# A change to a kernel

A Trainium2 kernel in raw Bass for eight cores. Each change is traced through the code before it is run; then its result is given, and at the end why.

## The inputs

From the reference program:

~~~python
kernel_name = 'mk_recurrent_d2_jaxref_r8_0ba7a1'
~~~

The reference program's inputs, by name, type and shape, before any split over the cores:

~~~text
L0_attn_x: float32 [4, 256, 512]
L0_attn_wq: float32 [512, 512]
L0_attn_wk: float32 [512, 512]
L0_attn_wv: float32 [512, 512]
L0_attn_wo: float32 [512, 512]
L0_ffn_gate_w: float32 [8, 512]
L0_ffn_gate_b: float32 [8]
L0_ffn_expert_w: float32 [8, 512, 512]
L0_ffn_expert_b: float32 [8, 512]
L1_attn_w_qkv: float32 [768, 512]
L1_attn_b_qkv: float32 [768]
L1_attn_w_dense: float32 [512, 512]
L1_attn_b_dense: float32 [512]
L1_ffn_router_w: float32 [4, 512]
L1_ffn_A: float32 [4, 16, 512]
L1_ffn_B: float32 [4, 512, 16]
~~~

## The kernel

This version passes the check below. Parts that the changes do not touch are left out, as marked.

~~~python
from collections import namedtuple
from contextlib import ExitStack
import numpy as np
import concourse.bass as bass
from concourse import mybir
from concourse.alu_op_type import AluOpType as ALU
F32 = mybir.dt.float32
F16 = mybir.dt.float16
BF16 = mybir.dt.bfloat16
U32 = mybir.dt.uint32
ACT = mybir.ActivationFunctionType
AX = mybir.AxisListType
CORES = 8
BATCH, SEQ, C = 4, 256, 512
P = 128
TILES = SEQ // P
CH = C // P
QT = (TILES, 1)
HEADS, HD = 32, 16
KV_HEADS = 8
GROUP = 4
PAIRS = GROUP // 2
GROUPS = HEADS // GROUP
BLK = 64
MAXROW = 3 * HD
FLAG = MAXROW + 2
BIG = 32768.0
VW = 2 * HD + 1
EXPERTS = 8
# ... lines 30 to 39 left out
LATE = W_QKV0 // 512
UNITS = EXPERTS + 1
ROUTER_AT = EXPERTS
A_AT = EXPERTS + LORA
W_SMALL = A_AT + LORA * RANK
# ... lines 45 to 50 left out
def build(nc, a):
    ctx = ExitStack()
    with ctx:
# ... lines 54 to 57 left out
        w_all = sb("w_all", [P, EXPERTS, 2, CH, 512], F16)
# ... lines 59 to 71 left out
        identb = sb("identb", [P, P], BF16)
        ones = sb("ones", [P, P], F16)
        upper = sb("upper", [P, P], F16)
        mask_qk = sb("mask_qk", [P, P], BF16)
        mask_kq = sb("mask_kq", [P, P], BF16)
# ... lines 77 to 86 left out
        xT = sb("xT", [P, 2, CH, SEQ], F16)
        xT_at = nc.sbuf_base - 2 * CH * SEQ * 2
        xs = [[nc.alloc_sbuf_tensor_at(f"xs{i}{c}", [P, SEQ], F16, offset=xT_at + 2 * SEQ * (CH * i + c)) for c in range(CH)] for i in range(2)]
        x_nat = ffn[:].rearrange("p t n -> p (t n)").bitcast(F16).rearrange("p (i t n) -> p i t n", i=2, t=TILES)
        aT = [sb(f"aT{l}", [P, 2, CH, P * QT[l]], F16) for l in range(2)]
        qs = [sb(f"qs{l}", [P, QT[l], HEADS, BLK], F16) for l in range(2)]
        ks0, ks1 = sb("ks0", [P, TILES, HEADS, BLK], F16), sb("ks1", [P, TILES, KV_HEADS, 2, BLK], F16)
        ks = [ks0[:], ks1[:].rearrange("p t h r k -> p t (h r) k")]
        y_split = ks0[:].rearrange("p t h k -> p (t h k)")[:, 0:2 * TILES * C].rearrange("p (i t n) -> p i t n", i=2, t=TILES)
# ... lines 96 to 102 stand in the diff
        rot, cosx = p32, p32[:, W_QKV1:2 * W_QKV1]
        p_his = sb("p_his", [P, 2, 3 * 512], F16)
        p_hi = [p_his[:, i, :] for i in range(2)]
        x32T = p_his[:].rearrange("p i n -> p (i n)").bitcast(F32)[:, 0:CH * SEQ].rearrange("p (c n) -> p c n", c=CH)
        p_lo = sb("p_lo", [P, 3 * 512], F16)
        perm = p_lo[:, 0:TILES * SEQ].rearrange("p (t n) -> p t n", t=TILES)
        iota = p_lo[:, TILES * SEQ:(TILES + 1) * SEQ]
        permT = sb("permT", [P, TILES, SEQ], F16)
        recip = sb("recip", [P, TILES, GROUP])
        attn = [sb(f"attn{l}", [P, QT[l], P]) for l in range(2)]
        logits = [sb(f"logits{l}", [P, QT[l], 8]) for l in range(2)]
        top = [sb(f"top{l}", [P, QT[l], 8]) for l in range(2)]
        top_at = [sb(f"top_at{l}", [P, QT[l], 8], U32) for l in range(2)]
        top_f = [sb(f"top_f{l}", [P, QT[l], 2]) for l in range(2)]
        chosen = sb("chosen", [P, TILES, EXPERTS], F16)
        below = sb("below", [P, TILES, EXPERTS], F16)
        place = sb("place", [P, TILES, EXPERTS])
        slot_of = sb("slot_of", [P, TILES])
        early = sb("early", [P, EXPERTS])
        first = sb("first", [P, 1], mybir.dt.int32)
        twice = sb("twice", [P, EXPERTS])
        apart = sb("apart", [P, EXPERTS])
        mine = sb("mine", [P, UNITS])
        chosenT = sb("chosenT", [EXPERTS, SEQ], F16)
# ... lines 127 to 135 left out
        psBW = ps("psBW", [P, 4, 512])
        psB, psW = psBW[:, 0:3, :], psBW[:, 3, :]
        psS = ps("psS", [P, 2, 512])
        psT = ps("psT", [P, 512])
        psO = ps("psO", [P, 512])
        tT = psT[:, :].bitcast(F16)
        o_ps = psO[:, 0:TILES * GROUP * (HD + 1)].rearrange("p (t h v) -> p t h v", t=TILES, h=GROUP)
        both = """x_in xn bn mv var rstd xt_ps xt_hi xt_lo proj small rope v_hi v_lo qk_hi qk_again qk_lo cleared logits top top_at top_f
            attn at_ps at_hi at_lo out th gated weighed"""
        one = """const x_32 x_out w_hi w_lo ones made masks rot cosx swap flags
# ... lines 146 to 152 stand in the diff
        pieces, until = [], {}
        def block_of(e):
            return (e + LATE) % EXPERTS
        def weight(name, dst, src, at, width):
            step = SLOT // width
            for c in range(0, CH, step):
                pieces.append((dst[:, :, c:c + step, at:at + width], src[c // step]))
            until[name] = len(pieces)
        def small_weight(name, dst, src):
            pieces.append((dst, src))
            until[name] = len(pieces)
        for part in range(3):
            weight(f"qkv0_{part}", w_all[:, part], a["w_qkv0"][part], 0, 512)
# ... lines 166 to 168 left out
        for e in range(EXPERTS):
            weight(f"exp{e}", w_all[:, block_of(e)], a["w_exp"][e], 0, 512)
# ... lines 171 to 176 left out
        def piece(i):
            dst, src = pieces[i]
# ... lines 179 to 199 left out
        def stacked(l, part, lo, hi):
            src = heads(rot, lo, hi)
# ... lines 202 to 211 left out
        def score_banks(l):
            return 3 if l == 0 else 2
# ... lines 214 to 232 left out
        def banked(jobs, order):
            out, i = [], 0
            for x in jobs:
# ... lines 236 to 241 left out
                if x[0] == "gather":
                    out.append(((3, 5)[x[1]], *x))
                    continue
                out.append((order[i % len(order)], *x))
# ... lines 246 to 256 left out
        K_AT = PAIRS * SEQ
        def turned_queries(l):
            w = P * QT[l]
            return tT[:, 0:PAIRS * w].rearrange("p (j n) -> p j n", j=PAIRS)
        def turned_chunk(l):
            return psW[:, 0:P * TILES] if l == 0 else psT[:, K_AT // 2:K_AT // 2 + P * QT[l]]
# ... lines 263 to 269 stand in the diff
        def exact_place(x):
            at, w = (0, 3 * 512) if x.layer == 0 else (2 * 512 * (x.group % 2), 2 * 512)
            return p32[:, at:at + w]
        def high_place(x):
            if x.layer == 1 and x.group % 3 == 2:
                return kT[1][:].rearrange("p j r n -> p (j r n)")
            return p_hi[x.group % (2, 3)[x.layer]][:, 0:512 * score_banks(x.layer)]
        def last_in_high_place(x):
            return x.n - 1 if x.layer == 0 or x.group < 2 else x.n - 2
        def low_place(x):
            if x.layer == 0 and x.group % 2 == 1:
                return w_o1[:].rearrange("p i c n -> p (i c n)")[:, 0:3 * 512]
            if x.group % 2 == 0:
                return p_lo[:, 0:512 * score_banks(x.layer)]
            return kT[0][:].rearrange("p j r n -> p (j r n)")
        SHARED = (GROUPS - 1, TILES * GROUPS - 1)
        def low_share(x):
            w = 512 * score_banks(x.layer)
            return w if x.n not in SHARED else w // 2
        def last_low(x):
            return max(x.n - 1, 0) if x.layer == 0 else max(GROUPS, x.n - 1)
# ... lines 291 to 308 left out
        @block.gpsimd
        def _(pool):
            pool.memset(minus_half[:], -0.5).then_inc(s["masks"], 1)
            pool.memset(mask_qk[:], 0.0).then_inc(s["masks"], 1)
            pool.memset(mask_kq[:], 0.0).then_inc(s["masks"], 1)
            pool.wait_ge(s["masks"], 3)
            pool.affine_select(out=mask_qk[:], in_=mask_qk[:], compare_op=ALU.is_ge, fill=NEG, base=0,
                               pattern=[[-1, P]], channel_multiplier=1).then_inc(s["masks"], 1)
            pool.affine_select(out=mask_kq[:], in_=mask_kq[:], compare_op=ALU.is_ge, fill=NEG, base=0,
                               pattern=[[1, P]], channel_multiplier=-1).then_inc(s["masks"], 1)
            def clear(l):
                for t in range(TILES):
                    pool.memset(ks[l][:, t, :, MAXROW:FLAG], 1.0)
                    last = pool.memset(ks[l][:, t, :, FLAG + 1:BLK], 0.0)
                for t in range(QT[l]):
# ... lines 324 to 332 stand in the diff
            pool.wait_ge(s["upper"], 1)
            pool.affine_select(out=upper[:], in_=upper[:], compare_op=ALU.is_gt, fill=0.0, base=0,
                               pattern=[[1, P]], channel_multiplier=-1).then_inc(s["upper"], 1)
            def rms(l, lo, hi, count):
                pool.wait_ge(s[f"var{l}"], count)
                pool.tensor_tensor(rstd[:, lo:hi], var_eps[:, lo:hi], minus_half[:, lo:hi], ALU.pow).then_inc(s[f"rstd{l}"], 1)
            def job(_, kind, *at):
# ... lines 340 to 342 left out
                elif kind == "stack":
                    l, t, part = at
                    if l == 0:
                        m = number0(t, part)
                        lo, hi = 512 * m, 512 * (m + 1)
                    else:
                        m, lo, hi = PROJ1[t, part]
                    pool.wait_ge(s[f"qk_hi{l}"], m + 1)
                    dst, src, low = stacks(l, t, part), stacked(l, part, lo, hi), (2 if part == 1 else 1) * HD
                    pool.tensor_tensor(dst[..., low:low + HD], src, dst[..., 0:HD], ALU.subtract).then_inc(s[f"qk_lo{l}"], 1)
# ... lines 353 to 359 left out
            def run0(these):
                pool.wait_ge(s["gather"], 2)
# ... lines 362 to 368 stand in the diff
            for t in range(TILES):
                rms(0, t, t + 1, t + 1)
            clear(1)
            program(job, run0, run1)
        @block.scalar
        def _(act):
            so_far = Pieces()
            def split(up_to):
                for i in so_far.until(up_to):
                    act.wait_ge(*staged(i))
                    if i == until[f"exp{EXPERTS - LATE - 1}"]:
                        act.wait_ge(s["v_ps"], TILES)
                    dst, src = piece(i)
                    act.activation(dst[:, 0], src, ACT.Copy, scale=WS).then_inc(s["w_hi"], 1)
            def job(bank, kind, *at):
                ps = bank_of[bank]
                half = ps.bitcast(F16)
                if kind in ("weights", "high"):
                    split(*at)
                elif kind == "turn":
                    l, t = at
                    act.wait_ge(s[f"xt_ps{l}"], done(l, t))
                    if l == 0:
                        act.activation(x32T[:, :, t * P:(t + 1) * P], ps.rearrange("p (c n) -> p c n", c=CH),
                                       ACT.Copy, scale=XS * WS).then_inc(s["x_32"], 1)
                    act.activation(xT[:, 0, :, t * P:(t + 1) * P], ps.rearrange("p (c n) -> p c n", c=CH),
                                   ACT.Copy, scale=XS).then_inc(s[f"xt_hi{l}"], 1)
                elif kind == "proj":
                    l, t, part = at
                    if l == 0 and part < 2:
# ... lines 399 to 404 left out
                        act.activation(dst2[:, :, 1], src2[:, :, 0], ACT.Copy, scale=rope0[:, t, 2:3]).then_inc(s["rot"], 1)
                    elif l == 0:
                        act.wait_ge(s["v_ps"], t + 1)
                        act.activation(vs[0][:, t, :, 0:HD], heads(ps, 0, 512), ACT.Copy, scale=OUT).then_inc(s["v_hi0"], 1)
                    elif part == 1:
                        act.wait_ge(s["proj1"], PROJ1[t, part][0] + 1)
                        act.activation(vs[1][:, t, :, 0:HD], heads(ps, 128, 256), ACT.Copy, scale=OUT).then_inc(s["v_hi1"], 1)
                elif kind == "stack":
                    l, t, part = at
                    if l == 0:
                        m = number0(t, part)
                        lo, hi = 512 * m, 512 * (m + 1)
                    else:
                        m, lo, hi = PROJ1[t, part]
                    dst = stacks(l, t, part)
                    act.wait_ge(s[f"rope{l}"], m + 1)
                    act.activation(dst[..., 0:HD], stacked(l, part, lo, hi), ACT.Copy).then_inc(s[f"qk_hi{l}"], 1)
                    j = 1 if part == 1 else 2
                    act.activation(dst[..., j * HD:(j + 1) * HD], stacked(l, part, lo, hi), ACT.Copy).then_inc(s[f"qk_again{l}"], 1)
                elif kind == "natural":
                    act.wait_ge(s["xn0"], TILES)
                    act.activation(x_nat[:, 0], xn[:], ACT.Copy, scale=XS).then_inc(s["nat_hi"], 1)
                elif kind == "gather" and at[0] == 0:
                    act.wait_ge(s["gather"], 1)
                    for c in range(CH):
                        last = act.activation(xs[0][c][:], psBW[:, c // 2, SEQ * (c % 2):SEQ * (c % 2 + 1)], ACT.Copy)
                    last.then_inc(s["xs_hi"], 1)
                elif kind == "chosen":
                    act.wait_ge(s["chosen_T"], 1)
                    act.activation(permT[:], half[:, 0:TILES * SEQ].rearrange("p (t n) -> p t n", t=TILES), ACT.Copy, scale=XS * WS).then_inc(s["permT"], 1)
                    act.activation(chosenT[:], half[0:EXPERTS, TILES * SEQ:(TILES + 1) * SEQ], ACT.Copy, scale=XS).then_inc(s["chosenT"], 1)
                elif kind == "split_y":
                    t, = at
                    act.wait_ge(s["mixed"], UNITS - 1 + t)
                    act.activation(y_split[:, 0, t, :], ffn[:, t, :], ACT.Copy, scale=OUT).then_inc(s["y_hi"], 1)
# ... lines 440 to 446 left out
                elif kind == "queries" and at[0] == 0:
                    act.wait_ge(s["queries1"], 1)
                    act.activation(qT1[:, 0:GROUPS // 2, :, :], half.rearrange("p (g j n) -> p g j n", j=PAIRS, n=P),
# ... lines 450 to 458 stand in the diff
                elif kind == "delta":
                    act.wait_ge(s["delta"], 1)
                    act.activation(th[:, 1, :], ps, ACT.Tanh, scale=0.5 * OUT).then_inc(s["th1"], 1)
            def turned(x):
                act.wait_ge(s["t1"], x.n + 1)
                act.activation(qT[x.group % 2][:], turned_queries(x.layer), ACT.Copy).then_inc(s["q_t"], 1)
            def with_maxima(x):
                act.wait_ge(s["t2"], x.n + 1)
                act.activation(qmT[:, :, 0:P * QT[x.layer]], turned_queries(x.layer), ACT.Copy).then_inc(s["qm_t"], 1)
            def softmax(x, part):
                n, w = x.n, score_banks(x.layer)
                scale = HD ** -0.5 if x.layer == 0 else 1.0 / HD
                src = scores_place(x).rearrange("p a n -> p (a n)")
                if part == 0:
# ... lines 473 to 475 left out
                    act.activation(high_place(x), src, ACT.Exp, scale=scale).then_inc(s["p_hi"], 1)
                else:
# ... lines 478 to 481 left out
                    act.activation(exact_place(x), src, ACT.Exp, scale=scale).then_inc(s["p32"], 1)
            def chunk_hi(x):
                l, c = x.layer, x.group // 2
                act.wait_ge(s[f"at_ps{l}"], c + 1)
                act.activation(aT[l][:, 0, c, :], turned_chunk(l), ACT.Copy, scale=XS).then_inc(s[f"at_hi{l}"], 1)
# ... lines 487 to 528 left out
        def _(dve):
# ... lines 530 to 533 left out
            def split(up_to):
                for i in so_far.until(up_to):
                    dst, src = piece(i)
# ... lines 537 to 541 left out
            def norm_var(l, lo, hi, count):
# ... lines 543 to 546 left out
                dve.tensor_scalar(var_eps[:, lo:hi], mv[:, lo:hi, 1], EPS, None, ALU.add).then_inc(s[f"var{l}"], 1)
# ... lines 548 to 551 left out
            def largest(l):
                wait_alone(f"logits{l}", QT[l])
                for t in range(QT[l]):
                    dve.max(top[l][:, t, :], logits[l][:, t, :]).then_inc(s[f"top{l}"], 1)
                wait_alone(f"top{l}", QT[l])
                for t in range(QT[l]):
                    dve.max_index(top_at[l][:, t, :], top[l][:, t, :], logits[l][:, t, :]).then_inc(s[f"top_at{l}"], 1)
                dve.wait_ge(s[f"top_at{l}"], QT[l])
# ... lines 560 to 565 left out
            def choose():
                largest(0)
                dve.wait_ge(s["top_f0"], 1)
                for t in range(TILES):
                    dve.tensor_scalar(chosen[:, t, :], iota8, top_f[0][:, t, 0:1], None, ALU.is_equal)
                    last = dve.tensor_scalar(below[:, t, :], iota8, top_f[0][:, t, 0:1], None, ALU.is_gt)
                last.then_inc(s["chosen"], 1)
            def slots_of(ps):
                dve.wait_ge(s["ranks"], 1)
                rank, start = ps[:, 0:TILES * EXPERTS].rearrange("p (t e) -> p t e", t=TILES), ps[:, TILES * EXPERTS:(TILES + 1) * EXPERTS]
                dve.tensor_tensor(place[:], rank, chosen[:], ALU.mult).then_inc(s["place"], 1)
                dve.tensor_scalar(early[:], start, XS * P, None, ALU.is_lt).then_inc(s["early"], 1)
                dve.wait_ge(s["place"], 1)
                dve.tensor_reduce(slot_of[:], place[:], AX.X, ALU.add).then_inc(s["slot_of"], 1)
                dve.wait_ge(s["early"], 1)
                with nc.allow_low_precision(reason="a whole number up to 8"):
                    dve.tensor_reduce(first[:], early[:], AX.X, ALU.add).then_inc(s["first"], 1)
                dve.wait_ge(s["slot_of"], 1)
                for t in range(TILES):
                    last = dve.tensor_scalar(perm[:, t, :], iota, slot_of[:, t:t + 1], None, ALU.is_equal)
                last.then_inc(s["perm"], 1)
# ... lines 587 to 606 left out
            def gates():
# ... lines 608 to 620 left out
                dve.tensor_tensor(each, each, r_gate[:].unsqueeze(2).broadcast_to([P, LORA, RANK]), ALU.mult).then_inc(s["mid"], 1)
# ... lines 622 to 634 left out
            def job(bank, kind, *at):
# ... lines 636 to 661 left out
                elif kind == "gather" and at[0] == 1:
                    dve.wait_ge(s["gather"], 2)
                    for c in range(CH):
                        last = dve.tensor_copy(xs[1][c][:], psBW[:, 2 + c // 2, SEQ * (c % 2):SEQ * (c % 2 + 1)])
                    last.then_inc(s["xs_lo"], 1)
# ... lines 667 to 677 left out
                elif kind == "proj":
                    l, t, part = at
                    if l == 0 and part < 2:
                        m = number0(t, part)
                        dst = rot[:, 512 * m:512 * (m + 1)]
# ... lines 683 to 685 left out
                    if l == 1:
                        n_h, half = KV_HEADS if part == 1 else HEADS // 2, HD // 2
                        w = HD * n_h
                        m, at_lo, at_hi = PROJ1[t, part]
                        dst = heads(rot, at_lo, at_hi)
# ... lines 691 to 693 left out
                        for lo in (0, half):
                            hi = half - lo
# ... lines 696 to 698 left out
                        dve.tensor_tensor(heads(cosx, at_lo, at_hi), heads(ps, 0, w),
                                          cos1[:, t, :].unsqueeze(1).broadcast_to([P, n_h, HD]), ALU.mult).then_inc(s["cosx"], 1)
# ... lines 701 to 704 left out
                    if part == (2, 1)[l]:
                        lo, hi = (0, 512) if l == 0 else (128, 256)
# ... lines 707 to 709 left out
                elif kind == "expert":
                    u, = at
                    dve.wait_ge(s["expert"], u + 1)
# ... lines 713 to 717 left out
                    dst = ffn[:].rearrange("p t n -> p (t n)")[:, bass.ds(in_second(u) * (C // EXPERTS), C)] if u < EXPERTS else ffn[:, 1, :]
# ... lines 719 to 738 left out
                elif kind == "queries" and at[0] == 1:
                    dve.wait_ge(s["queries1"], 2)
                    dve.tensor_copy(qT1[:, GROUPS // 2:GROUPS, :, :],
                                    ps.bitcast(F16).rearrange("p (g j n) -> p g j n", j=PAIRS, n=P)).then_inc(s["q_in"], 1)
# ... lines 743 to 751 stand in the diff
                                             op0=ALU.add, op1=ALU.mult).then_inc(s["gated1"], 1)
                elif kind == "out1":
                    dve.wait_ge(s["gated1"], 1)
# ... lines 755 to 758 left out
                    dve.wait_ge(s["weighed1"], 1)
                    dve.tensor_tensor(result, result, x0[:, 1, :], ALU.add).then_inc(s["final"], 1)
            def k_turned(x):
# ... lines 762 to 780 stand in the diff
                w = QT[l]
                if n:
# ... lines 783 to 788 left out
                at = GROUP * HD * (g % 2)
                dst = attn[l][:, :, at:at + GROUP * HD].rearrange("p t (h d) -> p t h d", d=HD)
                dve.tensor_tensor(dst, o_ps[:, 0:w, :, 0:HD], recip[:, 0:w].unsqueeze(3).broadcast_to([P, w, GROUP, HD]),
                                  ALU.mult).then_inc(s[f"attn{l}"], 1)
            def low_rest(x):
                lo, hi = low_share(x), 512 * score_banks(x.layer)
                dve.wait_ge(s["p32"], x.n + 1)
                dve.wait_ge(s["pv"], last_low(x))
                dve.tensor_tensor(low_place(x)[:, lo:hi], exact_place(x)[:, lo:hi], high_place(x)[:, lo:hi],
                                  ALU.subtract).then_inc(s["p_lo_rest"], 1)
            def chunk_lo(x):
                l, c = x.layer, x.group // 2
# ... lines 801 to 805 left out
                return (EXPERTS - loaded[0] + u) & EXPERTS
            def run0(these):
# ... lines 808 to 825 stand in the diff
                        k_turned(these[k + 2])
                    split(split_by[2 * k + 2])
                    job(0, "expert", k)
# ... lines 829 to 832 left out
                job(7, "expert", EXPERTS)
# ... lines 834 to 837 left out
            def run1(these):
                maxima(these[0])
                for k in range(GROUPS + 1):
                    if k + 1 < GROUPS:
                        maxima(these[k + 1])
# ... lines 843 to 851 left out
                            job(*x)
                outputs(these[GROUPS - 1])
# ... lines 854 to 862 stand in the diff
            dve.memset(ones[:], XS).then_inc(s["ones"], 1)
            for t in range(TILES):
# ... lines 865 to 869 left out
            dve.tensor_copy(identb[:], ident32).then_inc(s["made"], 1)
            program(job, run0, run1)
        @block.tensor
        def _(pe):
            def keep_warm(out, n):
                for _ in range(n):
                    pe.matmul(out, ones[:], ones[:].unsqueeze(1).broadcast_to([P, GROUP, P]), start=True, stop=True)
# ... lines 877 to 880 left out
            def product(out, lhs, t, w, lo, start=True, part=(0, STEPS)):
                at = slice(t * P, (t + 1) * P)
# ... lines 883 to 905 left out
            def turn_q(x):
                q, g, w = qs[x.layer], x.group, QT[x.layer]
                for j in range(PAIRS):
                    for t in range(w):
                        h = GROUP * g + 2 * j
                        at = (j * w + t) * P
                        last = pe.transpose(tT[:, at:at + P], q[:, t, h:h + 2, :].rearrange("p h k -> p (h k)"), ident16[:])
                return last
            def turn_qk(x):
                g, n = x.group, x.n
# ... lines 916 to 923 left out
                for t in range(TILES):
                    for j in range(PAIRS):
                        at, h = K_AT + j * SEQ + t * P, GROUP * g + 2 * j
                        last = pe.transpose(tT[:, at:at + P], ks0[:, t, h:h + 2, :].rearrange("p h k -> p (h k)"), ident16[:])
                last.then_inc(s["t1"], 1)
            def scores(x, lo=0, hi=3):
                l, k, n = x
                used = maxima_before(n)
                if l == 0:
# ... lines 933 to 959 stand in the diff
                if n:
                    pe.wait_ge(s["p32"], last_in_place(x))
# ... lines 962 to 987 stand in the diff
                pe.wait_ge(s["p_lo"], n + 1)
                if low_share(x) < 512 * score_banks(l):
# ... lines 990 to 992 left out
                free(6)
                if n:
                    pe.wait_ge(s[f"attn{(n - 1) // GROUPS}"], (n - 1) % GROUPS + 1)
                for h in range(GROUP):
                    v = GROUP * g + h if l == 0 else g
                    for i in range(QT[l]):
# ... lines 999 to 1007 stand in the diff
                                      skip_group_check=True)
                            last = pe.matmul(o_ps[:, i, h, :], low_place(x)[:, at:at + P], vs[l][:, kt, v, 0:HD + 1], start=False,
                                             stop=kt == t, skip_group_check=True)
                last.then_inc(s["pv"], 1)
            def turn_chunk(x):
                l, g, _ = x
                if l == 0:
                    free(0)
# ... lines 1016 to 1019 left out
                for t in range(QT[l]):
                    last_ = pe.transpose(turned_chunk(l)[:, t * P:(t + 1) * P], attn[l][:, t, :], ident32)
                last_.then_inc(s[f"at_ps{l}"], 1)
            def taken(kind, *at):
# ... lines 1024 to 1029 left out
                    if l == 1:
                        return s["rope1"], PROJ1[t, part][0] + 1
                    return (s["v_lo0"], t + 1) if part == 2 else (s["rope0"], number0(t, part) + 1)
# ... lines 1033 to 1039 stand in the diff
                    return s["gated0"], done(1, at[0])
                if kind == "ranks":
                    return s["perm"], 1
# ... lines 1043 to 1048 left out
            def free(bank):
                if bank in held:
                    pe.wait_ge(*held.pop(bank))
            def job(bank, kind, *at, lo=0, hi=STEPS):
                if not on_pe((kind, *at)):
                    return
                ps = bank_of[bank]
                half = ps.bitcast(F16)
                if lo == 0 and kind != "out0_rest":
                    free(bank)
                if hi == STEPS and kind not in ("out0", "keep_warm"):
                    held[bank] = taken(kind, *at)
# ... lines 1061 to 1069 left out
                elif kind == "small":
# ... lines 1071 to 1073 left out
                    for i in range(QT[l]):
                        width = EXPERTS if l == 0 else W_SMALL - ROUTER_AT
# ... lines 1076 to 1129 left out
                elif kind == "expert":
# ... lines 1131 to 1135 left out
                    unit_product(ps, u).then_inc(s["expert"], 1)
# ... lines 1137 to 1150 left out
                elif kind == "out0":
# ... lines 1152 to 1154 left out
                    pe.wait_ge(s["s_max"], maxima_before(GROUPS))
# ... lines 1156 to 1162 left out
                elif kind == "queries":
# ... lines 1164 to 1170 left out
                    last_.then_inc(s["queries1"], 1)
                elif kind == "keys":
# ... lines 1173 to 1179 left out
                    last_.then_inc(s["keys1"], 1)
                elif kind == "mid":
                    pe.wait_ge(s["mid_lo"], 1)
                    pe.wait_ge(s["p32"], TILES * GROUPS - 1)
                    pe.transpose(half[:, 0:P], mid16[:].rearrange("p a n -> p (a n)"), ident16[:]).then_inc(s["mid_ps"], 1)
                elif kind == "delta":
                    pe.wait_ge(s["w_lo"], halves(N))
                    pe.wait_ge(s["s_max"], maxima_before(TILES * GROUPS))
# ... lines 1188 to 1191 left out
                elif kind == "out1":
                    pe.wait_ge(s["at_lo1"], hi // 3)
                    last_ = product(ps, aT[1], 0, w_o1, 0, start=False, part=(lo, hi))
                    if hi == STEPS:
                        last_.then_inc(s["out1"], 1)
            loaded = []
            def run0(these):
                turn_qk(these[0])
                for x in banked(lead, (2,)):
# ... lines 1201 to 1224 stand in the diff
                job(7, "expert", EXPERTS)
                values(these[GROUPS - 1])
                job(out0_bank(1), "out0", 1)
                turn_chunk(these[GROUPS - 1])
                job(y_bank(1), "y", 1)
            def run1(these):
                pe.wait_ge(s["at_lo0"], CH)
                scores(these[0])
# ... lines 1233 to 1240 stand in the diff
                        if k > 4:
# ... lines 1242 to 1247 stand in the diff
                    if 0 < k < GROUPS:
                        for x in beside1.get(k, []):
                            job(*x)
                    if k == GROUPS:
                        job(*end[0], lo=0, hi=3)
# ... lines 1253 to 1258 left out
                job(*end[0], lo=3, hi=6)
                values(these[GROUPS - 2])
                job(*end[0], lo=6, hi=STEPS - 3)
# ... lines 1262 to 1264 left out
            def out1_bias(bank, _):
                pe.wait_ge(s["s_max"], maxima_before(TILES * GROUPS))
                add_row(bank_of[bank], B_O)
            def job_or_rest(bank, kind, *at):
                job(bank, kind, *at, lo=STEPS - 3 if kind == "out1" else 0)
            program(job_or_rest, run0, run1)
def kernel(**inputs):
# ... lines 1272 to 1274 left out
    rows = np.arange(W_QKV1).reshape(KV_HEADS, GROUP + 2, HD)
    order = np.concatenate([rows[:, :GROUP].ravel(), rows[:, GROUP].ravel(), rows[:, GROUP + 1].ravel()])
# ... lines 1277 to 1301 left out
    for core in range(CORES):
        b, half = divmod(core, TILES)
# ... lines 1304 to 1320 left out
~~~

## The check

Each version is built for the chip and then run in the instruction-level simulator with its race detector on. The run must end, and the outputs must be finite and agree with the reference within bounds. A version can fail by a data race, a semaphore race, a deadlock, NaN or inf, wrong values, a read of memory that it has not written, or a refusal by the build. The simulator fills memory that was never written with NaN and refuses most reads of bytes that still belong to an earlier tile.

## Change 1, to the kernel above

~~~diff
--- before.py
+++ after.py
@@ -96,7 +96,8 @@
         vs = [sb("vs0", [P, TILES, HEADS, VW], F16), sb("vs1", [P, TILES, KV_HEADS, VW], F16)]
         qT = [sb(f"qT{i}", [P, PAIRS, SEQ], F16) for i in range(2)]
         kT = [sb(f"kT{i}", [P, PAIRS, 2, SEQ], F16) for i in range(2)]
-        kT1 = w_all[:, LATE].rearrange("p a c (r n) -> p (a c) r n", r=2)
+        kT0 = [k[:].rearrange("p j r n -> p (j r n)")[:, 0:PAIRS * SEQ].rearrange("p (j n) -> p j n", j=PAIRS) for k in kT]
+        kT1 = w_all[:, LATE].rearrange("p a c (r n) -> p (a c) r n", r=2)[:, :, 0, :]
         qT1 = w_all[:, LATE + 1].rearrange("p a c (j n) -> p (a c) j n", j=PAIRS)[:, :, :, 0:P]
         qmT = sb("qmT", [P, PAIRS, SEQ], F16)
         p32 = sb("p32", [P, 4 * 512])
@@ -146,7 +147,7 @@
             mid_raw chosen chosen_T chosenT permT ranks place slot_of early first perm upper nat_hi nat_lo gather xs_hi xs_lo sel twice apart mine ffn_in expert mixed y_hi y_lo y_ps resid
             t1 q_t k_t s_ps s_max t2 qm_t st p32 p_hi p_lo p_lo_rest pv recip
             r_bias r_exp r_first r_sel r_eg r_sum r_rec r_gate mid mid_hi mid_lo mid_ps midT delta v_ps final
-            queries1 keys1 q_in k_in off_diag"""
+            queries1 keys1 q_in k_in"""
         names = one.split() + [n + l for n in both.split() for l in "01"] + [f"staged{i}" for i in range(SLOTS)]
         s = {n: ctx.enter_context(nc.semaphore("s_" + n)) for n in names}
         block = ctx.enter_context(nc.Block())
@@ -263,7 +264,11 @@
         def queries(x, pair):
             return qT[x.group % 2][:, pair, :] if x.layer == 0 else qT1[:, x.group, pair, :]
         def keys(x, pair):
-            return kT[x.group % 2][:, pair, :, :] if x.layer == 0 else kT1[:, x.group, :, :]
+            return kT0[x.group % 2][:, pair, :] if x.layer == 0 else kT1[:, x.group, :]
+        def late_at(l, e, kt, j):
+            if l == 0:
+                return 512 * e + SEQ * j if kt == 0 else 2 * 512 + PAIRS * P * e + P * j
+            return 512 * e + PAIRS * P * kt + P * j
         def scores_place(x):
             at = 0 if x.layer == 0 else 2 * (x.group % 2)
             return psBW[:, at:at + score_banks(x.layer), :]
@@ -324,9 +329,6 @@
                     pool.memset(qs[l][:, t, :, MAXROW:FLAG], 0.0)
                     last = pool.memset(qs[l][:, t, :, FLAG + 1:BLK], 0.0)
                 last.then_inc(s[f"cleared{l}"], 1)
-            def clear_keys():
-                pool.wait_ge(s["expert"], UNITS)
-                pool.memset(w_all[:, LATE].rearrange("p a c n -> p (a c n)").bitcast(F32), 0.0).then_inc(s["off_diag"], 1)
             clear(0)
             pool.iota(iota, [[int(XS), SEQ]], base=0, channel_multiplier=0, allow_small_or_imprecise_dtypes=True)
             pool.memset(upper[:], XS).then_inc(s["upper"], 1)
@@ -362,7 +364,6 @@
                 pool.memset(ffn[:], 0.0).then_inc(s["ffn_in"], 1)
                 for x in these:
                     low_parts(x)
-                clear_keys()
             def run1(these):
                 for x in these:
                     low_parts(x)
@@ -450,9 +451,9 @@
                                    ACT.Copy).then_inc(s["q_in"], 1)
                 elif kind == "keys":
                     at = slice(at[0] * KV_HEADS // 2, (at[0] + 1) * KV_HEADS // 2)
-                    act.wait_ge(s["keys1"], at.start // (KV_HEADS // 2) + 1)
-                    act.wait_ge(s["off_diag"], 1)
-                    act.activation(kT1[BLK:P, at, 1, :], half.rearrange("p (h n) -> p h n", n=SEQ)[BLK:P], ACT.Copy).then_inc(s["k_in"], 1)
+                    if at.start:
+                        act.wait_ge(s["keys1"], 2)
+                        act.activation(kT1[:, at, :], half.rearrange("p (h n) -> p h n", n=SEQ), ACT.Copy).then_inc(s["k_in"], 1)
                 elif kind == "mid":
                     act.wait_ge(s["mid_ps"], 1)
                     act.activation(midT[:], half[:, 0:P], ACT.Copy).then_inc(s["midT"], 1)
@@ -743,9 +744,10 @@
                 elif kind == "keys":
                     half = ps.bitcast(F16).rearrange("p (h n) -> p h n", n=SEQ)
                     at = slice(at[0] * KV_HEADS // 2, (at[0] + 1) * KV_HEADS // 2)
-                    dve.wait_ge(s["keys1"], at.start // (KV_HEADS // 2) + 1)
-                    dve.wait_ge(s["off_diag"], 1)
-                    dve.tensor_copy(kT1[0:BLK, at, 0, :], half[0:BLK]).then_inc(s["k_in"], 1)
+                    if at.start == 0:
+                        dve.wait_ge(s["keys1"], 1)
+                        dve.wait_ge(s["expert"], UNITS)
+                        dve.tensor_copy(kT1[:, at, :], half).then_inc(s["k_in"], 1)
                 elif kind == "delta":
                     dve.wait_ge(s["th1"], 1)
                     dve.scalar_tensor_tensor(out=th[:, 1, :], in0=th[:, 1, :], scalar=1.0, in1=ps,
@@ -762,19 +764,18 @@
                 dve.wait_ge(s["q_t"], x.n + 1)
                 if x.n > 1:
                     dve.wait_ge(s["st"], x.n - 1)
-                dst, src = kT[x.group % 2], tT[:, K_AT:K_AT + PAIRS * SEQ].rearrange("p (j n) -> p j n", j=PAIRS)
-                dve.tensor_copy(dst[0:BLK, :, 0, :], src[0:BLK])
-                dve.tensor_copy(dst[BLK:P, :, 1, :], src[BLK:P]).then_inc(s["k_t"], 1)
+                dve.tensor_copy(kT0[x.group % 2], tT[:, K_AT:K_AT + PAIRS * SEQ].rearrange("p (j n) -> p j n", j=PAIRS)).then_inc(s["k_t"], 1)
             def maxima(x, lo=0, hi=3):
                 at, first, q = maxima_before(x.n), GROUP * x.group, qs[x.layer]
                 for j in range(lo, min(hi, score_banks(x.layer))):
                     dve.wait_ge(s["s_ps"], at + j + 1)
                     if x.layer == 0 and j == 0:
-                        out, src = q[:, 0, first:first + GROUP, MAXROW], psS[:, at % 2, :].rearrange("p (h k) -> p h k", h=GROUP)
+                        out = q[:, 0, first:first + GROUP, MAXROW].rearrange("p (j e) -> p e j", e=2)
+                        src = psS[:, :, 0:PAIRS * P].rearrange("p e (j k) -> p e j k", j=PAIRS)
                     else:
-                        pair = j - (x.layer == 0)
-                        out = q[:, QT[x.layer] - 1, first + PAIRS * pair:first + PAIRS * (pair + 1), MAXROW]
-                        src = psS[:, (at + j) % 2, :].rearrange("p (h k) -> p h k", h=PAIRS)
+                        e = j - (x.layer == 0)
+                        out = q[:, QT[x.layer] - 1, first:first + GROUP, MAXROW].rearrange("p (j e) -> p e j", e=2)[:, e, :]
+                        src = psS[:, e, :].rearrange("p (j k) -> p j k", j=PAIRS)
                     dve.tensor_reduce(out, src, AX.X, ALU.max, negate=True).then_inc(s["s_max"], 1)
             def outputs(x):
                 l, g, n = x
@@ -808,18 +809,18 @@
                 k_turned(these[0])
                 for x in banked(lead, (2,)):
                     job(*x)
-                maxima(these[0], 0, 2)
+                maxima(these[0], 0, 1)
                 k_turned(these[1])
-                maxima(these[0], 2, 3)
+                maxima(these[0], 1, 3)
                 split(split_by[0])
                 dve.wait_ge(s["first"], 1)
                 loaded.append(dve.value_load(first[0:1, 0:1], min_val=1, max_val=EXPERTS))
                 for k in range(GROUPS):
                     if k + 1 < GROUPS:
-                        maxima(these[k + 1], 0, 2)
+                        maxima(these[k + 1], 0, 1)
                     split(split_by[2 * k + 1])
                     if k + 1 < GROUPS:
-                        maxima(these[k + 1], 2, 3)
+                        maxima(these[k + 1], 1, 3)
                     if k > 2 and k % 2 == 1:
                         chunk_lo(these[k - 2])
                     if k + 2 < GROUPS:
@@ -854,9 +855,6 @@
                 for x in beside1[GROUPS]:
                     job(*x)
                 chunk_lo(these[GROUPS - 1])
-            for i in range(2):
-                dve.memset(kT[i][BLK:P, :, 0, :], 0.0)
-                dve.memset(kT[i][0:BLK, :, 1, :], 0.0)
             for l in range(2):
                 dve.memset(vs[l][:, :, :, HD:HD + 1], 1.0)
             dve.memset(logits[1][:, :, LORA:8], NEG)
@@ -933,27 +931,26 @@
                     pe.wait_ge(s["k_t"], n + 1)
                 elif k % (GROUPS // 2) == 0:
                     pe.wait_ge(s["q_in"], k // (GROUPS // 2) + 1)
-                    pe.wait_ge(s["k_in"], 2 * (k // (GROUPS // 2) + 1))
-                for i in range(lo, min(hi, score_banks(l))):
-                    u = used + i
-                    free(1 + u % 2)
-                    if u > 1:
-                        pe.wait_ge(s["s_max"], u - 1)
-                    bank = psS[:, u % 2, :]
-                    if l == 0 and i == 0:
-                        pe.matmul(bank.rearrange("p (h k) -> p h k", h=GROUP), identb[:], mask_qk[:].unsqueeze(1).broadcast_to([P, GROUP, P]),
-                                  start=True, stop=False, skip_group_check=True)
-                        for j in range(PAIRS):
-                            last = pe.matmul(bank[:, 2 * P * j:2 * P * (j + 1)].rearrange("p (h k) -> p h k", h=2), queries(x, j)[:, 0:P],
-                                             keys(x, j)[:, :, 0:P], start=False, stop=True, skip_group_check=True)
-                        last.then_inc(s["s_ps"], 1)
-                    else:
-                        j = i - (l == 0)
-                        bank = bank.rearrange("p (h k) -> p h k", h=2)
-                        pe.matmul(bank[:, :, P:SEQ], identb[:], mask_qk[:].unsqueeze(1).broadcast_to([P, 2, P]), start=True, stop=False,
+                    pe.wait_ge(s["k_in"], k // (GROUPS // 2) + 1)
+                free(1)
+                free(2)
+                for t in range(TILES - QT[l], TILES):
+                    first = 0 if t == 0 else score_banks(l) - 2
+                    if not lo <= first < hi:
+                        continue
+                    pe.wait_ge(s["s_max"], used + first)
+                    width, at = P * (t + 1), P * (t - TILES + QT[l])
+                    for e in range(2):
+                        bank = psS[:, e, 0:PAIRS * width].rearrange("p (j k) -> p j k", j=PAIRS)
+                        pe.matmul(bank[:, :, P * t:width], identb[:], mask_qk[:].unsqueeze(1).broadcast_to([P, PAIRS, P]), start=True, stop=False,
                                   skip_group_check=True)
-                        pe.matmul(bank, queries(x, j)[:, P * (QT[l] - 1):P * QT[l]], keys(x, j), start=False, stop=True,
-                                  skip_group_check=True).then_inc(s["s_ps"], 1)
+                    for j in range(PAIRS):
+                        for e in range(2):
+                            rows = slice(BLK * e, BLK * (e + 1))
+                            last = pe.matmul(psS[:, e, j * width:(j + 1) * width], queries(x, j)[rows, at:at + P], keys(x, j)[rows, 0:width],
+                                             start=False, stop=True, skip_group_check=True)
+                            if j == PAIRS - 1 and (e == 1 or t == TILES - 1):
+                                last.then_inc(s["s_ps"], 1)
             def scores_t(x):
                 l, k, n = x
                 pe.wait_ge(s["qm_t"], n + 1)
@@ -962,26 +959,22 @@
                 place = scores_place(x)
                 for bank in ((3, 4, 5) if l == 0 else ((3, 4), (5, 0))[k % 2]):
                     free(bank)
+                def block(e, kt, j):
+                    rows = slice(BLK * e, BLK * (e + 1))
+                    lo, width = late_at(l, e, kt, j), P * (QT[l] - kt * (QT[l] - 1))
+                    return pe.matmul(place[:].rearrange("p a n -> p (a n)")[:, lo:lo + width], keys(x, j)[rows, P * kt:P * (kt + 1)],
+                                     qmT[rows, j, P * QT[l] - width:P * QT[l]], start=False, stop=True, skip_group_check=True)
+                for e in range(2):
+                    bank = place[:, e, :].rearrange("p (j q) -> p j q", j=PAIRS)[:, :, 0:P] if l == 0 else place[:, e, PAIRS * P:].rearrange("p (j q) -> p j q", j=PAIRS)
+                    pe.matmul(bank, identb[:], mask_kq[:].unsqueeze(1).broadcast_to([P, PAIRS, P]), start=True, stop=False, skip_group_check=True)
                 if l == 0:
-                    for j in range(PAIRS):
-                        out = place[:, j, :].rearrange("p (h q) -> p h q", h=2)
-                        pe.matmul(out[:, :, 0:P], identb[:], mask_kq[:].unsqueeze(1).broadcast_to([P, 2, P]), start=True, stop=False,
-                                  skip_group_check=True)
-                        for h in range(2):
-                            pe.matmul(out[:, h, :], keys(x, j)[:, h, 0:P], qmT[:, j, :], start=False, stop=True, skip_group_check=True)
+                    pe.matmul(place[:, 2, :].rearrange("p (h q) -> p h q", h=GROUP), identb[:],
+                              mask_kq[:].unsqueeze(1).broadcast_to([P, GROUP, P]), start=True, stop=False, skip_group_check=True)
+                    order = [(0, 0, 0), (1, 1, 0), (1, 1, 1), (0, 0, 1), (1, 0, 0), (1, 0, 1), (0, 1, 0), (0, 1, 1)]
                 else:
-                    for j in range(PAIRS):
-                        for h in range(2):
-                            pe.matmul(place[:, 0, P * (2 * j + h):P * (2 * j + h + 1)], keys(x, j)[:, h, 0:P], qmT[:, j, 0:P],
-                                      start=True, stop=True, skip_group_check=True)
-                bank = place[:, 2 - l, :]
-                at = P * (QT[l] - 1)
-                pe.matmul(bank.rearrange("p (h q) -> p h q", h=GROUP), identb[:],
-                          mask_kq[:].unsqueeze(1).broadcast_to([P, GROUP, P]), start=True, stop=False, skip_group_check=True)
-                for j in range(PAIRS):
-                    for h in range(2):
-                        last = pe.matmul(bank[:, P * (2 * j + h):P * (2 * j + h + 1)], keys(x, j)[:, h, P:SEQ],
-                                         qmT[:, j, at:at + P], start=False, stop=True, skip_group_check=True)
+                    order = [(e, kt, j) for kt in range(TILES) for j in range(PAIRS) for e in range(2)]
+                for e, kt, j in order:
+                    last = block(e, kt, j)
                 last.then_inc(s["st"], 1)
             def values(x):
                 l, g, n = x
@@ -999,9 +992,9 @@
                         t = i + TILES - QT[l]
                         for kt in range(t + 1):
                             if l == 0:
-                                at = SEQ * h + P * t if kt == 0 else GROUP * SEQ + P * h
+                                at = late_at(0, h % 2, kt, h // 2) + P * t * (1 - kt)
                             else:
-                                at = 512 * kt + P * h
+                                at = late_at(1, h % 2, kt, h // 2)
                             pe.matmul(o_ps[:, i, h, :], high_place(x)[:, at:at + P], vs[l][:, kt, v, 0:HD + 1], start=kt == 0, stop=False,
                                       skip_group_check=True)
                             pe.matmul(o_ps[:, i, h, 0:HD], high_place(x)[:, at:at + P], vs[l][:, kt, v, HD + 1:VW], start=False, stop=False,
@@ -1033,7 +1026,7 @@
                 if kind == "expert":
                     return s["mixed"], at[0] + 1
                 if kind in ("queries", "keys"):
-                    return (s["q_in"], at[0] + 1) if kind == "queries" else (s["k_in"], 2 * (at[0] + 1))
+                    return (s["q_in"], at[0] + 1) if kind == "queries" else (s["k_in"], at[0] + 1)
                 if kind == "out0_rest":
                     return s["weighed0"], done(1, at[0])
                 if kind == "y":
@@ -1201,24 +1194,24 @@
                     job(*x)
                 pe.wait_ge(s["first"], 1)
                 loaded.append(pe.value_load(first[0:1, 0:1], min_val=1, max_val=EXPERTS))
-                scores(these[0], 0, 2)
+                scores(these[0], 0, 1)
                 turn_qk(these[1])
                 job(6, "chosen")
-                scores(these[0], 2, 3)
+                scores(these[0], 1, 3)
                 for k in range(GROUPS):
                     pe.wait_ge(s["s_max"], maxima_before(k + 1))
                     if k + 1 < GROUPS:
                         pe.wait_ge(s["k_t"], k + 2)
                     turn_q(these[k]).then_inc(s["t2"], 1)
                     if k + 1 < GROUPS:
-                        scores(these[k + 1], 0, 2)
+                        scores(these[k + 1], 0, 1)
                     if k + 2 < GROUPS:
                         turn_qk(these[k + 2])
                     if k > 2 and k % 2 == 1:
                         turn_chunk(these[k - 2])
                     scores_t(these[k])
                     if k + 1 < GROUPS:
-                        scores(these[k + 1], 2, 3)
+                        scores(these[k + 1], 1, 3)
                     job(0, "expert", k)
                     if k:
                         values(these[k - 1])
@@ -1233,8 +1226,6 @@
                 for x in beside1[0]:
                     job(*x)
                 for k in range(GROUPS + 1):
-                    if k + 1 < GROUPS:
-                        scores(these[k + 1])
                     if k < GROUPS:
                         pe.wait_ge(s["s_max"], maxima_before(these[k].n + 1))
                         pe.wait_ge(s["qm_t"], these[k].n)
@@ -1242,6 +1233,8 @@
                             pe.wait_ge(s["at_lo1"], (k - 3) // 2)
                         free(7)
                         turn_q(these[k]).then_inc(s["t2"], 1)
+                        if k + 1 < GROUPS:
+                            scores(these[k + 1])
                         scores_t(these[k])
                     if k < GROUPS and k > 1:
                         values(these[k - 2])
~~~

### Trace

1. Hunks in order.
 - `kT0` is a dense view of the first 512 columns of each `kT[i]`. `kT1` drops to its r=0 slice, [P, 8, 256].
 - Semaphore `off_diag` goes, and with it pool's `clear_keys` and its call.
 - `keys` returns [P, SEQ]; `late_at` is new.
 - Keys job: half 0 goes to DVE, half 1 to ACT; `k_in` counts 1 per half instead of 2.
 - `k_turned` becomes one copy.
 - `maxima` reads both psS banks for t=0, and bank e otherwise.
 - run0 splits move from (0,2)/(2,3) to (0,1)/(1,3) on DVE and PE. The `kT` memsets go.
 - `scores`, `scores_t` and the offsets in `values` are rewritten with 64-row operands.
 - In run1, `scores(these[k + 1])` moves behind `turn_q(these[k])`.

2. Names: is anything left waiting on `off_diag`? Both waits (ACT and DVE keys) are removed with the increment. `block` inside `scores_t` and `first` inside `scores` are function locals, so the outer ones remain intact.

3. Dense keys: do both 64-row halves of `kT1` hold keys? The old code took `half[0:BLK]` and `half[BLK:P]` of the same transposed head, and `ks1` is [.., KV_HEADS, 2, BLK]; both halves therefore held the head. The copy `kT1[:, at, :]` is [P, 4, 256], and `half` has 1024 fp16 = 4×256. The shapes match. For layer 0, `turn_qk` transposes heads h, h+1 into rows 0-63 and 64-127, and `kT0` keeps that.

4. Unwritten bytes: do the removed memsets leave a reader on stale memory? Every score matmul now uses one 64-row half with width at most 256, all written by the copies. The r=1 half of `kT[i]` is next used as `high_place` or `low_place`, which are written in full before `values`.

5. `scores`, layer 0, n=0. t=0: `first`=0, waits `s_max`≥0, width 128. Masks go to `[:, :, 0:128]` of banks e=0 and 1; four matmuls follow; one increment comes at j=1, e=1. t=1: `first`=3-2=1, waits `s_max`≥1, width 256, mask at 128:256, two increments at j=1 for e=0 and 1. That gives 3 per group. Layer 1: t=1 only, `first`=0, `at`=0, two increments. `maxima` waits `at+j+1`, which agrees in both layers.

6. Does the e=0 increment cover its bank? The matmul order is j0e0, j0e1, j1e0, j1e1. The increment on j1e0 follows j0e0, and the Trainium skill's TensorE page states that matmuls start and finish in program order. DVE then reads bank 0 while PE may write bank 1, which are different banks.
 Rewriting starts only at `s_max`≥`used+first`, which covers every earlier reduction: for n=1, t=0 that is 3, for t=1 it is 4. A middle group, n=11 in layer 1, waits for all of its predecessors.

7. Written bits: the mask matmul with start=True clears its whole bank. Score columns outside the mask have clear bits and are overwritten; masked columns add. For t=1 at j=0, columns 0:128 are overwritten and 128:256 add. These are the intended values.

8. Row tiles: two matmuls from different row halves in one bank could collide; the skill's PSUM page says different row tiles must not write one bank together. In `scores`, e selects both the half and the bank, so they are separate. In `scores_t`, layer 1, `late_at` gives 512·e + 256·kt + 128·j, again bank e.
 Layer 0, kt=1 puts both halves into bank 2. The order is (0,0,0), (1,1,0), (1,1,1), (0,0,1), (1,0,0), (1,0,1), (0,1,0), (0,1,1). Upper rows write bank 2 second and third; lower rows reach it seventh, after (0,0,1) of 256 columns and two more upper-row matmuls of 256 columns. Ordered finish puts (1,1,1) well before (0,1,0). The separation stands.

9. Layout in `scores_t` and `values`. Layer 0, kt=0: `lo`=512e+256j, width 256, `qmT` 0:256, diagonal mask on each pair's first 128. kt=1: `lo`=1024+256e+128j, width 128, `qmT` 128:256. `values` for h=3, t=1, kt=0: 512+256+128=896; kt=1: 1024+256+128=1408, within 1536. Layer 1 h=3, kt=1: 512+256+128=896, within 1024. All columns that Exp reads are written.

10. Legality: operands begin at partition 0 or 64, equal for both inputs, and the output spans 128 partitions. The t=0 `tensor_reduce` reads [P,2,2,128] across two banks; the advanced-details page allows several PSUM banks in one read. Its output [P,2,2] maps (j e) to head 2j+e, agreeing with the reduction for t=1.

11. `k_in`: could ACT's increment for half 1 satisfy a wait meant for DVE's half 0? ACT waits `keys1`≥2. The second keys job begins only after `free(bank)`; with the same bank as half 0, that is `k_in`≥1. The bank table is left out. The old count needed that too: `k_in`≥2 could have been met by DVE's two copies without ACT's first. `q_in` has the same form with ACT then DVE. No printed line breaks the order, though none proves it.

12. Overwriting expert weights: DVE waits `expert`≥UNITS. ACT has only `keys1`≥2, but that transpose follows the last expert matmul on PE in run0, and PE completes in order. The reads of `w_all[:, LATE]` are finished.

13. Reordered run1: is a cycle possible? PE at k now passes `qm_t`, `at_lo1`≥(k-3)//2 and `free(7)` before issuing `scores(these[k+1])`, while DVE opens iteration k with `maxima(these[k+1])`. At k=5 PE needs `at_lo1`≥1, so DVE must have done chunk 0 by the end of its iteration 4. `values(these[1])` is issued at k=3; the `k > 4` guard fits a chunk turned at k=4, and 2 needed at k=7 fits k=6. DVE's `chunk_lo` placement is in left-out lines. If it is in iteration 4 no cycle exists; if in 5, PE and DVE block each other. At k=0, `s_max`≥26 comes from `maxima(these[0])`, before the loop. At k=7, `scores` is skipped.

14. run0: DVE does `maxima(.,0,1)`, `k_turned(1)`, `maxima(.,1,3)`. PE does `scores(.,0,1)`, `turn_qk(1)`, `scores(.,1,3)`. PE's `s_max`≥1 is met by DVE's first step, so progress continues. `free(1)` and `free(2)` both occur in the first call, as the old u=0,1 pair did.

15. Weighing: counts, layout, bits and banks agree on the printed lines. The riskiest new access is the shared bank 2 in layer 0, closed by the `order` list; the residual doubts are the unseen `chunk_lo` position and keys banks. The forecast is a pass.

Verdict before the run: it passes the check (chance of passing: 75 in 100).

### Result

The version failed with a data race.

~~~text
PsumBankConflict: PSUM bank conflict (core 0): PE WRITE(psBW) and the earlier PE WRITE(psBW) both use PSUM bank 2, partitions 0-31, and nothing orders them: the earlier instruction is PE instruction #190 and engine PE is only synchronized with PE instructions through #170. PSUM collision: two Tensor Engine matmuls from different row tiles (stationary operands at SBUF partitions 64 and 0, tiling mode 64x128) write the same PSUM bank quadrant (partitions 0-127 and 0-127) without ordering. The PE array runs different row tiles of one tiling mode concurrently; on trn2 this is NRT error 1004 (PSUM_COLLISION) at 4 or more fp32 columns per matmul and silently wrong sums at 1-2 columns.
Prior Instruction I-1365 :  PE Matmult out=[dt.float32@psBW_set+1408:[[2048, 128], [1, 128]]] in=[dt.float16@qmT_set+33152:[[512, 64], [1, 128]], dt.float16@kT0_set+65920:[[1024, 64], [1, 128]]] start_tensor_calc=False stop_tensor_calc=True tile_size=(64, 128) tile_position=(64, 0) 
Current Instruction I-1369 :  PE Matmult out=[dt.float32@psBW_set+1024:[[2048, 128], [1, 128]]] in=[dt.float16@qmT_set+128:[[512, 64], [1, 128]], dt.float16@kT0_set+128:[[1024, 64], [1, 128]]] start_tensor_calc=False stop_tensor_calc=True tile_size=(64, 128) tile_position=(0, 0) 
~~~

## Trying a fix

In `scores_t`, layer 0, group 0, the prior write at psBW+1408 is 1024+256+128, block (1,1,1), with operands at partition 64. The current write at +1024 is block (0,1,0), with operands at partition 0. Both land in bank 2, because the new `late_at` gives kt=1 of both halves that bank. Step 8 saw the sharing but trusted `order` to separate them. Three blocks in between are no ordering: PE is synchronized only through #170, and the earlier write is #190. Each half has 768 columns, so three banks cannot be divided by half. A repair can make PE wait for the completion of (1,1,1) before (0,1,0). A semaphore on that matmul also covers (1,1,0), and (0,1,1) follows the wait. `scores` and layer 1 keep each half in its own bank.

~~~diff
--- before.py
+++ after.py
@@ -148,5 +148,5 @@
             t1 q_t k_t s_ps s_max t2 qm_t st p32 p_hi p_lo p_lo_rest pv recip
             r_bias r_exp r_first r_sel r_eg r_sum r_rec r_gate mid mid_hi mid_lo mid_ps midT delta v_ps final
-            queries1 keys1 q_in k_in"""
+            queries1 keys1 q_in k_in off_diag"""
         names = one.split() + [n + l for n in both.split() for l in "01"] + [f"staged{i}" for i in range(SLOTS)]
         s = {n: ctx.enter_context(nc.semaphore("s_" + n)) for n in names}
@@ -975,5 +975,9 @@
                     order = [(e, kt, j) for kt in range(TILES) for j in range(PAIRS) for e in range(2)]
                 for e, kt, j in order:
+                    if (l, e, kt, j) == (0, 0, 1, 0):
+                        pe.wait_ge(s["off_diag"], n + 1)
                     last = block(e, kt, j)
+                    if (l, e, kt, j) == (0, 1, 1, 1):
+                        last.then_inc(s["off_diag"], 1)
                 last.then_inc(s["st"], 1)
             def values(x):
~~~

Each layer 0 group adds one to `off_diag` at (1,1,1) and waits for n+1 before (0,1,0), so every upper-row write of bank 2 is finished. The increment precedes the wait on PE, so it cannot deadlock, and the next one comes after the wait. The semaphore total returns to that of the kernel before the change. The remaining risk is a later fault that this one hid: the reordered run1 against `chunk_lo`, or the keys banks. A pass is likelier. Chance of passing: 77 in 100.

The patched version passed the check.

The run confirms the missing order between the two row tiles in bank 2 as the fault, and shows no second one behind it; the patched version was not run on a chip. The patch cures it: PE waits for the completion of (1,1,1) before (0,1,0). It holds back the lower-row blocks of kt=1, and what PE issues after them, until (1,1,1) has completed; the 64-row operands and the dense keys stay.

## Why change 1 failed

The deciding rule is on the Trainium skill's PSUM page: different row tiles may not access one bank at the same time, and software must order them. Before the change each key operand spanned all 128 rows with zeros in the other half, so these matmuls used one row tile.

On a chip the result is unclear (not run). The TensorE page measures matmuls starting and ending in program order, and the intervening matmuls have 256 columns each, so an actual overlap may not occur. Nothing guarantees that, and an overlap would give error 1004.

The trace in hindsight. Step 8 went wrong. It found the right place and cited the right rule, then closed it with "Ordered finish puts (1,1,1) well before (0,1,0)", which treats a distance in the queue as an ordering. The loop `for e, kt, j in order:` had no wait and incremented `st` only at the end. Step 15 repeated the mistake by naming the `order` list as what closes the risk.

Steps 5 and 9 hold on recount, and step 8 is right that in `scores` and in layer 1 e selects the bank as well as the row tile. The doubts of steps 11 and 13 were not faults: the patched version keeps those lines and passed. Step 4 misnames the columns left over in `kT[i]`: `kT0` takes flat columns 0:512, which are all of j=0, so the rest is the j=1 half and not the r=1 half; no fault came of it.

To carry over. When a change splits matmuls into operands of fewer than 128 rows, list every PSUM bank quadrant with the row tiles and tiling modes that write it; where one has two row tiles of one tiling mode, look for a semaphore wait or an explicit drain that puts the earlier matmul's completion before the later matmul, since an interleaved issue order does not count as one.
